# Graph convolutions, skip LSTM and batch-normalised hidden layers on 16 batches

A Trainium2 kernel in raw Bass, and a series of changes to it. Each change is traced through the code, then its result is given.

Sixteen batches are handled in four rounds of four: two graph convolutions prepare LSTM input, the LSTM turns run on it, and the results of the round before are transposed, normalised, aggregated and put through a hidden layer. TensorE multiplies high and low float32r parts into PSUM banks, ScalarE applies activations and makes high parts, VectorE makes low parts, statistics and cell updates, and GpSimd applies the layer norms. SP loads `x` and spills `x1` and `z_ring` to DRAM. After the last round the twelve spilled batches are loaded back and joined with the four still in `z_ring` for two batch norms and the output layer. All order between engines comes from hand-placed counting semaphores, most of whose thresholds in the rounds grow with the round number through `at`.

## The inputs

The reference program's inputs, by name, type and shape:

~~~text
x: float32 [16, 512, 128]
adj: float32 [512, 512]
L0_gnn_Wg0: float32 [128, 128]
L0_gnn_bg0: float32 [128]
L0_gnn_Wg1: float32 [128, 128]
L0_gnn_bg1: float32 [128]
L0_gnn_Wih: float32 [4, 512, 128]
L0_gnn_Whh: float32 [4, 512, 128]
L0_gnn_bih: float32 [4, 512]
L0_gnn_bhh: float32 [4, 512]
L1_gnn_W1: float32 [256, 128]
L1_gnn_b1: float32 [256]
L1_gnn_g1: float32 [256]
L1_gnn_be1: float32 [256]
L1_gnn_W2: float32 [128, 256]
L1_gnn_b2: float32 [128]
L1_gnn_g2: float32 [128]
L1_gnn_be2: float32 [128]
~~~

## The kernel

This version passes the check below. Parts that the changes do not touch are left out, as marked.

~~~python
import concourse.bass as bass
from concourse import mybir
from contextlib import ExitStack
F32 = mybir.dt.float32
F32R = mybir.dt.float32r
ALU = mybir.AluOpType
ACT = mybir.ActivationFunctionType
AX = mybir.AxisListType
EPS = 1e-5
P = 128
CHUNKS = 4
T = CHUNKS * P
BATCHES = 16
PER_ROUND = 4
ROUNDS = BATCHES // PER_ROUND
HALVES = 2
MAX_SKIP = 4
CHAINS = 2
I_GATE, F_GATE, G_GATE, O_GATE = range(4)
STEPS = [(1, 0, 0, 1), (1, 0, 1, 1)] + [(p, s, 0, 2) for p in range(2, MAX_SKIP + 1) for s in range(p)]
TURNS = [(chain, *step) for step in STEPS for chain in range(CHAINS)]
N_TURNS = len(TURNS)
def gates_of(step):
    return (I_GATE, G_GATE, O_GATE) if step == 0 else (F_GATE, I_GATE, G_GATE, O_GATE)
GATES_BEFORE = [0]
for _t in TURNS:
    GATES_BEFORE.append(GATES_BEFORE[-1] + len(gates_of(_t[2])))
N_GATES = GATES_BEFORE[-1]
LATER_BEFORE = [0]
for _t in TURNS:
    LATER_BEFORE.append(LATER_BEFORE[-1] + (_t[2] > 0))
N_LATER = LATER_BEFORE[-1]
GATE_BANKS = 6
assert N_GATES % GATE_BANKS == 0
END_ORDER = list(range(BATCHES - PER_ROUND, BATCHES)) + list(range(BATCHES - PER_ROUND))
AGG0, LIN0, LIN1, AGG1 = range(4)
N_PRE = 4 * PER_ROUND
T_ORDER = [CHAINS * 0, 2, 1, 3]
T_AT = {b: j for j, b in enumerate(T_ORDER)}
PRE_AFTER = [[] for _ in range(N_TURNS)]
POST_AFTER = [[] for _ in range(N_TURNS)]
# ... lines 42 to 56 left out
def at(r, per_round, more):
    return r * per_round + more
def later(r, more):
    return not isinstance(r, int) or r > 0 or more > 0
def g_count(r, b):
    return 8 * (b // 2) + 7 + b % 2 if isinstance(r, int) and r == 0 else at(r, N_PRE, 4 * b + 4)
def build(nc, x, adj, Wg0, bg0, Wg1, bg1, Wih, Whh, bih, bhh, W1, b1, g1, be1, W2, b2, g2, be2, out):
    x_rows = x.rearrange("b (p c) d -> b p (c d)", c=CHUNKS)
    out_rows = out.rearrange("b (p c) d -> b p (c d)", c=CHUNKS)
    z_dram = nc.dram_tensor("z_spill", (BATCHES, P, HALVES * T), F32).ap()
    x1_dram = nc.dram_tensor("x1_spill", (BATCHES, P, T), F32).ap()
    whole = ExitStack()
    main = ExitStack()
    with whole:
        def sb(name, shape, dt=F32, ctx=whole):
            return ctx.enter_context(nc.sbuf_tensor(name, shape, dt))
        def pair(name, shape, ctx=whole):
            return [sb(f"{name}_{part}", shape, F32R, ctx) for part in ("hi", "lo")]
        def sem(name):
            return whole.enter_context(nc.semaphore(name))
# ... lines 77 to 135 left out
        gate_ps = [whole.enter_context(nc.psum_tensor(f"gate_ps{i}", [P, T], F32)) for i in range(GATE_BANKS)]
        pre_ps = whole.enter_context(nc.psum_tensor("pre_ps", [P, T], F32))
        post_ps = whole.enter_context(nc.psum_tensor("post_ps", [P, T], F32))
        def f32(ap):
            return ap.bitcast(F32)
# ... lines 141 to 146 left out
        wg_hi, wg_ready = sem("wg_hi"), sem("wg_ready")
        fix_part, fix_ready, deg_mm, deg_part, deg_ready = (
            sem("fix_part"), sem("fix_ready"), sem("deg_mm"), sem("deg_part"), sem("deg_ready"))
        dinv_ready, dscale_ready, dinv_mm, hat_part, hat_ready = (
            sem("dinv_ready"), sem("dscale_ready"), sem("dinv_mm"), sem("hat_part"), sem("hat_ready"))
        gates_mm, gates_act = sem("gates_mm"), sem("gates_act")
        fc_done, ig_done, cell_ready, tanh_ready = sem("fc_done"), sem("ig_done"), sem("cell_ready"), sem("tanh_ready")
        h_done, h_hi_done, h_lo_done = sem("h_done"), sem("h_hi_done"), sem("h_lo_done")
        xpre_in = [sem(f"xpre_in{i}") for i in range(2)]
        pre_stats, pre_y, pre_nhi, pre_nlo = (sem(f"pre_{n}") for n in ("stats", "y", "nhi", "nlo"))
        pre_mm, pre_hi, pre_lo = sem("pre_mm"), sem("pre_hi"), sem("pre_lo")
        x1_in = [sem(f"x1_in{i}") for i in range(PER_ROUND)]
        x1_out = [sem(f"x1_out{i}") for i in range(PER_ROUND)]
        z_out = [sem(f"z_out{i}") for i in range(PER_ROUND)]
        turn_mm, x1_ready = sem("turn_mm"), sem("x1_ready")
        post_stats, post_y, post_nhi, post_nlo = (sem(f"post_{n}") for n in ("stats", "y", "nhi", "nlo"))
        agg_mm, agg_hi, agg_lo = sem("agg_mm"), sem("agg_hi"), sem("agg_lo")
        hid_mm, z_ready, z_stats = sem("hid_mm"), sem("z_ready"), sem("z_stats")
        z_in = [sem(f"z_in{i}") for i in range(BATCHES - PER_ROUND)]
        x1b_in = sem("x1b_in")
        bn1_mv, bn1_var, bn1_rstd, bn1_scale, bn1_part, bn1_ready = (
            sem(f"bn1_{n}") for n in ("mv", "var", "rstd", "scale", "part", "ready"))
        bn2_mv, bn2_var, bn2_rstd, bn2_scale, bn2_part, bn2_ready = (
            sem(f"bn2_{n}") for n in ("mv", "var", "rstd", "scale", "part", "ready"))
        t_dve, t_pool, hid_hi, hid_lo, out_mm, z2_ready, z2_stats = (
# ... lines 172 to 174 left out
        BANKS = ([("adj", c) for c in range(CHUNKS)] + [("vec", 0), ("rowsum", 0)]
                 + [("wih", p) for p in range(MAX_SKIP)] + [("whh", p) for p in range(MAX_SKIP - 1)] + [("wlin", 0)])
        BANK_AT = {kind_i: k for k, kind_i in enumerate(BANKS)}
        PROLOGUE = [("bank", k) for k in range(4)] + [("bank", 4), ("bank", 5)]
# ... lines 179 to 186 left out
        def pre_number(b, k):
            return 8 * (b // 2) + 2 * k + b % 2
        def z_end(b):
            return z_back[:, b, :] if b < BATCHES - PER_ROUND else z_ring[:, b - (BATCHES - PER_ROUND), :]
        def pre_parts(k, b, ps, i):
            if k == AGG0:
                return [part[:, :] for part in agg[i]], ps[:, :], ACT.Copy
            if k == LIN0:
                return [part[:, :, :] for part in h1[i]], ps[:, :].rearrange("h (p c) -> h c p", c=CHUNKS), ACT.Relu
            if k == LIN1:
                return [part[:, :, :].rearrange("p c h -> p (c h)") for part in u1[i]], ps[:, :], ACT.Copy
            return [part[:, b, :] for part in lstm_in], ps[:, :], ACT.Relu
        block = whole.enter_context(nc.Block())
        @block.gpsimd
        def _(pool):
            nc.gpsimd.memset(ident[:, :], 0.0).then_inc(consts_ready, 1)
            pool.wait_ge(consts_ready, 1)
            nc.gpsimd.affine_select(out=ident[:, :], in_=ident[:, :], compare_op=ALU.not_equal, fill=1.0,
                                    base=0, pattern=[[-1, P]], channel_multiplier=1).then_inc(consts_ready, 1)
            nc.gpsimd.memset(f32(ones_r[:, :]), 1.0)
            for tile, value in ((minus_half, -0.5), (minus_one, -1.0), (eps, EPS)):
                nc.gpsimd.memset(tile[:, :], value)
            nc.gpsimd.memset(f32(bg0_row[:, :]), 0.0)
            nc.gpsimd.memset(f32(bg1_row[:, :]), 0.0)
            nc.gpsimd.memset(f32(rowsum_row[:, :]), 0.0)
            nc.gpsimd.memset(ones_f[:, :], 1.0).then_inc(consts_ready, 1)
            def layer_norm(n, y, src, mv, ln, stats, ready):
                pool.wait_ge(stats, n + 1)
                nc.gpsimd.tensor_tensor(ln[:, 0, :], mv[:, :, 1], eps[:, :], ALU.add)
                nc.gpsimd.tensor_tensor(ln[:, 2, :], mv[:, :, 0], minus_one[:, :], ALU.mult)
                nc.gpsimd.drain()
                nc.gpsimd.tensor_tensor(ln[:, 1, :], ln[:, 0, :], minus_half[:, :], ALU.pow)
                nc.gpsimd.drain()
                for c in range(CHUNKS):
                    last = nc.gpsimd.tensor_scalar(y[:, c * P:(c + 1) * P], src[:, c * P:(c + 1) * P],
                                                   ln[:, 2, c:c + 1], ln[:, 1, c:c + 1], ALU.add, ALU.mult)
                last.then_inc(ready, 1)
            def norm_pre(n, b):
                layer_norm(n, x_pre[:, b % 2, :], x_pre[:, b % 2, :], mv_pre, ln_pre,
                           pre_stats, pre_y)
            def norm_post(n, b):
                layer_norm(n, y_post, x1[:, b, :], mv_post, ln_post, post_stats, post_y)
            for kind, b in PROLOGUE:
                if kind == "norm":
                    norm_pre(b, b)
            def round_(r, pre, post):
                for n in range(N_TURNS):
                    if pre:
                        for kind, b in PRE_AFTER[n]:
                            if kind == "stats":
                                norm_pre(at(r, PER_ROUND, PER_ROUND + b), b)
# ... lines 238 to 241 left out
                    if isinstance(r, int) and r == 0 and n == 2:
                        pool.wait_ge(deg_ready, 1)
                        nc.gpsimd.tensor_tensor(dinv[:, :], deg[:, :], minus_half[:, :], ALU.pow)\
                            .then_inc(dinv_ready, 1)
# ... lines 246 to 249 left out
            for b in range(PER_ROUND):
                norm_post((ROUNDS - 1) * PER_ROUND + b, b)
            def batch_norm(bn, var, rstd):
                nc.gpsimd.tensor_tensor(bn[:, 3, :], bn[:, 2, :], minus_half[:, 0:bn.shape[2]], ALU.pow)\
                    .then_inc(rstd, 1)
            pool.wait_ge(bn1_var, 1)
            batch_norm(bn1, bn1_var, bn1_rstd)
            pool.wait_ge(bn1_ready, 1)
            for k, b in enumerate(END_ORDER):
                if b < BATCHES - PER_ROUND:
                    pool.wait_ge(z_in[b], 16)
                zz = z_end(b)[:, T:2 * T]
                nc.gpsimd.tensor_scalar(zz, zz, bn1[:, 4, 1:2], bn1[:, 5, 1:2], ALU.mult, ALU.add)\
                    .then_inc(t_pool, 1)
            pool.wait_ge(bn2_var, 1)
            batch_norm(bn2, bn2_var, bn2_rstd)
            pool.wait_ge(bn2_ready, 1)
            for k, b in enumerate(END_ORDER):
                if k % 3 == 2:
                    zz = z_end(b)
                    nc.gpsimd.tensor_scalar(zz[:, T:2 * T], zz[:, 0:T], bn2[:, 4, 0:1], bn2[:, 5, 0:1],
                                            ALU.mult, ALU.add).then_inc(y_pool, 1)
        @block.sync
        def _(sp):
            for b in range(PER_ROUND):
                sp.sem_inc(z_out[b], 16)
            sp.dma_start(adj_raw[:, :, :], adj.rearrange("(c p) s -> p c s", p=P)).then_inc(adj_in, 16)
            sp.dma_start(x_pre[:, 0, :], x_rows[0]).then_inc(xpre_in[0], 16)
            sp.dma_start(x_pre[:, 1, :], x_rows[1]).then_inc(xpre_in[1], 16)
            for p in range(MAX_SKIP):
                sp.dma_start(wih_raw[:, 4 * p:4 * p + 4, :], Wih[p].rearrange("(g h) d -> h g d", g=4))\
                    .then_inc(wih_in[p], 16)
            for p in range(1, MAX_SKIP):
                sp.dma_start(whh_raw[:, 4 * p:4 * p + 4, :], Whh[p].rearrange("(g h) d -> h g d", g=4))\
                    .then_inc(whh_in[p - 1], 16)
            def load_x_pre(n, b):
                sp.wait_ge(pre_nlo, n - 1)
                sp.dma_start(x_pre[:, b % 2, :], x_rows[n]).then_inc(xpre_in[b % 2], 16)
            load_x_pre(2, 2)
            load_x_pre(3, 3)
            sp.wait_ge(deg_mm, 1)
            sp.wait_ge(fix_ready, 1)
            def round_(r, pre, post):
                if pre:
                    load_x_pre(at(r, PER_ROUND, 4), 0)
                    load_x_pre(at(r, PER_ROUND, 5), 1)
                if post:
                    for j, b in enumerate(T_ORDER):
                        sp.wait_ge(x1_ready, at(r, PER_ROUND, j + 1 - PER_ROUND))
                        sp.dma_start(x1_dram[at(r, PER_ROUND, b - PER_ROUND)], x1[:, b, :]).then_inc(x1_out[b], 16)
                for b in range(PER_ROUND):
                    if pre and b < 2:
                        load_x_pre(at(r, PER_ROUND, 6 + b), 2 + b)
                    if post:
                        sp.wait_ge(x1_out[b], at(r, 16, 0))
                        sp.wait_ge(post_y, at(r, PER_ROUND, b + 1 - PER_ROUND))
                    sp.dma_start(x1[:, b, :], x_rows[at(r, PER_ROUND, b)]).then_inc(x1_in[b], 16)
                    if post:
                        sp.wait_ge(z_ready, at(r, 2 * PER_ROUND, 2 * b + 2 - 2 * PER_ROUND))
                        sp.dma_start(z_dram[at(r, PER_ROUND, b - PER_ROUND)], z_ring[:, b, :]).then_inc(z_out[b], 16)
            round_(0, True, False)
            with sp.Fori(1, ROUNDS - 1) as r:
                round_(r, True, True)
            round_(ROUNDS - 1, False, True)
            for b in T_ORDER:
                sp.wait_ge(x1_ready, (ROUNDS - 1) * PER_ROUND + T_AT[b] + 1)
                sp.dma_start(x1_dram[(ROUNDS - 1) * PER_ROUND + b], x1[:, b, :]).then_inc(x1_out[b], 16)
            sp.wait_ge(h_lo_done, ROUNDS * N_TURNS)
            for b in range(PER_ROUND):
                sp.wait_ge(z_out[b], 16 * ROUNDS)
            for b in range(BATCHES - PER_ROUND):
                sp.dma_start(z_back[:, b, :], z_dram[b]).then_inc(z_in[b], 16)
            for b in range(PER_ROUND):
                sp.wait_ge(x1_out[b], 16 * ROUNDS)
            sp.dma_start(x1_back[:, :, :], x1_dram.rearrange("b p n -> p b n")).then_inc(x1b_in, 16)
            for k, b in enumerate(END_ORDER):
                sp.wait_ge(fin_ready, k + 1)
                sp.dma_start(out_rows[b], x1_back[:, b, :]).then_inc(stored, 16)
            sp.wait_ge(stored, 16 * BATCHES)
        @block.scalar
        def _(act):
            act.dma_start(wg_raw[:, 0, :], Wg0).then_inc(wlin_in, 16)
            act.dma_start(wg_raw[:, 1, :], Wg1).then_inc(wlin_in, 16)
            act.dma_start(w1_raw, W1.rearrange("(a h) d -> h a d", a=HALVES)).then_inc(wlin_in, 16)
            act.dma_start(w2_raw, W2.rearrange("o (a h) -> o a h", a=HALVES)).then_inc(wlin_in, 16)
            act.dma_start(vec_rows[0:16, :], bih.rearrange("p (g h) -> (p g) h", g=4)).then_inc(small_in, 16)
            act.dma_start(bhh_rows[:, :], bhh.rearrange("p (g h) -> (p g) h", g=4)).then_inc(small_in, 16)
            for row, v in ((V_B1, b1), (V_G1, g1), (V_BE1, be1)):
                act.dma_start(vec_rows[row:row + 2, :], v.rearrange("(a h) -> a h", a=HALVES)).then_inc(small_in, 16)
            for row, v in ((V_B2, b2), (V_G2, g2), (V_BE2, be2), (V_BE2 + 1, be2)):
                act.dma_start(vec_rows[row:row + 1, :], v.rearrange("(a h) -> a h", a=1)).then_inc(small_in, 16)
            for i, v in enumerate((bg0, bg1)):
                act.dma_start(bias_rows[:, i, :], v.partition_broadcast(P)).then_inc(small_in, 16)
            act.wait_ge(wlin_in, 64)
            nc.scalar.activation(wg0[0][:, :], wg_raw[:, 0, :], ACT.Copy)
            nc.scalar.activation(wg1[0][:, :], wg_raw[:, 1, :], ACT.Copy).then_inc(wg_hi, 1)
            act.wait_ge(small_in, 11 * 16)
            act.wait_ge(consts_ready, 3)
            for row in (0, 32, 64):
                nc.scalar.activation(bg0_row[row:row + 1, :], bias_rows[row:row + 1, 0, :], ACT.Copy)
# ... lines 350 to 354 left out
            def bank_hi(k):
                kind, i = BANKS[k]
                act.wait_ge(setup_mm, k + 1)
                ps = gate_ps[k % GATE_BANKS]
                if kind == "adj":
# ... lines 360 to 379 left out
                last.then_inc(setup_hi, 1)
            def normed(n, y, dst, ready, done):
                act.wait_ge(ready, n + 1)
                nc.scalar.activation(dst[0][:, :, :].rearrange("p c d -> p (c d)"), y, ACT.Relu).then_inc(done, 1)
            def pre_unit(k, q, b, ps, i):
                act.wait_ge(pre_mm, q + 1)
                dst, src, func = pre_parts(k, b, ps, i)
                nc.scalar.activation(dst[0], src, func).then_inc(pre_hi, 1)
            for kind, i in PROLOGUE:
                if kind == "bank":
                    bank_hi(i)
                elif kind == "norm":
                    normed(i, x_pre[:, i % 2, :], nrm[i % 2], pre_y, pre_nhi)
                else:
                    pre_unit(kind, pre_number(i, kind), i, (pre_ps, post_ps)[i % 2], i % 2)
            def hid_out(rho, b, half, ps, spilled):
                act.wait_ge(hid_mm, at(rho, 2 * PER_ROUND, 2 * b + half + 1))
                if spilled:
                    act.wait_ge(z_out[b], at(rho, 16, 16))
                nc.scalar.activation(z_ring[:, b, half * T:(half + 1) * T], ps[:, :], ACT.Identity,
                                     bias=vec[:, V_B1 + half:V_B1 + half + 1]).then_inc(z_ready, 1)
            def agg_out(rho, b, ps, i):
                act.wait_ge(agg_mm, at(rho, PER_ROUND, b + 1))
                nc.scalar.activation(agg[i][0][:, :], ps[:, :], ACT.Copy).then_inc(agg_hi, 1)
            def round_(r, pre, post):
                first_post = isinstance(r, int) and r == 1
                for n, (chain, p, step, sub, nb) in enumerate(TURNS):
                    size = nb * (T // p)
                    if later(r, n - CHAINS + 1):
                        if not (isinstance(r, int) and r == 0 and n < CHAINS):
                            act.wait_ge(h_lo_done, at(r, N_TURNS, n - CHAINS + 1))
                    for j, g in enumerate(gates_of(step)):
                        k = GATES_BEFORE[n] + j
                        act.wait_ge(gates_mm, at(r, N_GATES, k + 1))
                        nc.scalar.activation(gate[:, chain, g, 0:size], gate_ps[k % GATE_BANKS][:, 0:size],
                                             ACT.Tanh if g == G_GATE else ACT.Sigmoid,
                                             bias=gate_bias[:, 4 * (p - 1) + g:4 * (p - 1) + g + 1])\
                            .then_inc(gates_act, 1)
                    act.wait_ge(cell_ready, at(r, N_TURNS, n + 1))
                    nc.scalar.activation(gate[:, chain, G_GATE, 0:size], cell[:, chain, 0:size], ACT.Tanh)\
                        .then_inc(tanh_ready, 1)
# ... lines 421 to 447 left out
            for k, b in enumerate(END_ORDER):
                def z2_out(k):
                    act.wait_ge(out_mm, k + 1)
                    nc.scalar.activation(z_end(END_ORDER[k])[:, 0:T], gate_ps[k % GATE_BANKS][:, :], ACT.Identity,
                                         bias=vec[:, V_B2:V_B2 + 1]).then_inc(z2_ready, 1)
                act.wait_ge(t_dve, k + 1)
                act.wait_ge(t_pool, k + 1)
                if k >= 2:
                    act.wait_ge(out_mm, k - 1)
                nc.scalar.activation(hid[k % 2][0][:, :, :].rearrange("p a t -> p (a t)"), z_end(b), ACT.Relu)\
                    .then_inc(hid_hi, 1)
                if k >= 1:
                    z2_out(k - 1)
            z2_out(BATCHES - 1)
            act.wait_ge(bn2_ready, 1)
            for k, b in enumerate(END_ORDER):
                if k % 3 != 2:
# ... lines 465 to 468 left out
        def _(dve):
            def low(dst, src, hi, relu=False):
                if relu:
                    return nc.vector.scalar_tensor_tensor(out=dst, in0=src, scalar=0.0, in1=f32(hi),
                                                          op0=ALU.max, op1=ALU.subtract)
                return nc.vector.tensor_tensor(dst, src, f32(hi), ALU.subtract)
# ... lines 475 to 483 left out
            def bank_lo(k):
# ... lines 485 to 504 left out
                        last = low(lo, ps[:, 2 * n * P:2 * (n + 1) * P], hi)
                last.then_inc(setup_lo, 1)
            def stats(src, bn, mv, ready):
                for c in range(CHUNKS):
                    nc.vector.bn_stats(bn[:, c, :], src[:, c * P:(c + 1) * P])
                nc.vector.drain()
                for c in range(CHUNKS):
                    last = nc.vector.bn_aggr(mv[:, c, :], bn[:, c, :])
                last.then_inc(ready, 1)
            def stats_pre(rho, b):
                dve.wait_ge(xpre_in[b % 2], at(rho, 32, 16 * (b // 2 + 1)))
                stats(x_pre[:, b % 2, :], bn_pre, mv_pre, pre_stats)
            def stats_post(rho, b):
                dve.wait_ge(x1_ready, at(rho, PER_ROUND, T_AT[b] + 1))
                stats(x1[:, b, :], bn_post, mv_post, post_stats)
            def normed(n, y, dst, hi_done, done):
                dve.wait_ge(hi_done, n + 1)
                hi, lo = (part[:, :, :].rearrange("p c d -> p (c d)") for part in dst)
                low(lo, y, hi, relu=True).then_inc(done, 1)
            def pre_unit(k, q, b, ps, i):
                dve.wait_ge(pre_hi, q + 1)
                dst, src, func = pre_parts(k, b, ps, i)
                low(dst[1], src, dst[0], relu=func == ACT.Relu).then_inc(pre_lo, 1)
            for kind, i in PROLOGUE:
                if kind == "bank":
# ... lines 530 to 534 left out
                            last = nc.vector.tensor_tensor(deg_fix[:, c, :], adj_raw[:, c, c * P:(c + 1) * P],
                                                           ident[:, :], ALU.mult)
                        last.then_inc(fix_part, 1)
                        dve.wait_ge(fix_part, 1)
                        for c in range(CHUNKS):
                            last = nc.vector.tensor_tensor(deg_fix[:, c, :], ident[:, :], deg_fix[:, c, :],
                                                           ALU.subtract)
                        last.then_inc(fix_ready, 1)
                elif kind == "norm":
                    stats_pre(0, i)
                    normed(i, x_pre[:, i % 2, :], nrm[i % 2], pre_nhi, pre_nlo)
                else:
                    pre_unit(kind, pre_number(i, kind), i, (pre_ps, post_ps)[i % 2], i % 2)
            def turned(rho, b, ps):
                dve.wait_ge(turn_mm, at(rho, PER_ROUND, T_AT[b] + 1))
                dve.wait_ge(x1_in[b], at(rho, 16, 16))
                nc.vector.tensor_tensor(x1[:, b, :], ps[:, :], x1[:, b, :], ALU.add).then_inc(x1_ready, 1)
            def agg_out(rho, b, ps, i):
                dve.wait_ge(agg_hi, at(rho, PER_ROUND, b + 1))
                low(agg[i][1][:, :], ps[:, :], agg[i][0][:, :]).then_inc(agg_lo, 1)
            def hid_stats(rho, b, half):
                dve.wait_ge(z_ready, at(rho, 2 * PER_ROUND, 2 * b + half + 1))
                nc.vector.bn_stats(stats1[:, half, at(rho, PER_ROUND, b), :],
                                   z_ring[:, b, half * T:(half + 1) * T]).then_inc(z_stats, 1)
# ... lines 559 to 593 left out
            def round_(r, pre, post):
                for n, (chain, p, step, sub, nb) in enumerate(TURNS):
# ... lines 596 to 602 left out
                    if step > 0:
                        m = LATER_BEFORE[n]
                        dve.wait_ge(gates_act, at(r, N_GATES, k + 1))
                        nc.vector.tensor_tensor(c_, f_, c_, ALU.mult).then_inc(fc_done, 1)
                        dve.wait_ge(gates_act, at(r, N_GATES, k + 3))
                        nc.vector.tensor_tensor(i_, i_, g_, ALU.mult).then_inc(ig_done, 1)
                        dve.wait_ge(fc_done, at(r, N_LATER, m + 1))
                        dve.wait_ge(ig_done, at(r, N_LATER, m + 1))
                        nc.vector.tensor_tensor(c_, c_, i_, ALU.add).then_inc(cell_ready, 1)
                    else:
                        dve.wait_ge(gates_act, at(r, N_GATES, k + 2))
                        nc.vector.tensor_tensor(c_, i_, g_, ALU.mult).then_inc(cell_ready, 1)
                    dve.wait_ge(tanh_ready, at(r, N_TURNS, n + 1))
                    if step == p - 1:
                        def tokens(part):
                            return part[:, b0:b0 + nb, step:windows * p:p]
# ... lines 619 to 625 left out
                    dve.wait_ge(h_done, at(r, N_TURNS, n + 1))
                    nc.vector.tensor_copy(hi, h).then_inc(h_hi_done, 1)
                    dve.wait_ge(h_hi_done, at(r, N_TURNS, n + 1))
                    low(lo, h, hi).then_inc(h_lo_done, 1)
                    if isinstance(r, int) and r == 0:
                        hat_steps(n)
                    if pre:
                        for kind, b in PRE_AFTER[n]:
                            if kind == "stats":
                                stats_pre(r + 1, b)
                            elif kind == "norm":
                                normed(at(r, PER_ROUND, PER_ROUND + b), x_pre[:, b % 2, :], nrm[0], pre_nhi, pre_nlo)
                            else:
                                pre_unit(kind, at(r, N_PRE, N_PRE + 4 * b + kind), b, pre_ps, 0)
                    if post:
                        rho = r - 1
                        for kind, b in POST_AFTER[n]:
                            if kind == "turn":
                                turned(rho, b, post_ps)
                            elif kind == "stats":
                                stats_post(rho, b)
                            elif kind == "norm":
                                normed(at(rho, PER_ROUND, b), y_post[:, :], nrm[1], post_nhi, post_nlo)
                            elif kind == "agg":
                                agg_out(rho, b, post_ps, 1)
                            else:
                                hid_stats(rho, b, int(kind[-1]))
            round_(0, True, False)
            with dve.Fori(1, ROUNDS - 1) as r:
                round_(r, True, True)
            round_(ROUNDS - 1, False, True)
            rho = ROUNDS - 1
            for b in T_ORDER:
                turned(rho, b, (pre_ps, post_ps)[T_AT[b] % 2])
            stats_post(rho, 0)
            normed(rho * PER_ROUND, y_post[:, :], nrm[0], post_nhi, post_nlo)
            for b in range(PER_ROUND):
                if b + 1 < PER_ROUND:
                    stats_post(rho, b + 1)
                agg_out(rho, b, gate_ps[b % 2], b % 2)
                if b + 1 < PER_ROUND:
                    normed(rho * PER_ROUND + b + 1, y_post[:, :], nrm[(b + 1) % 2], post_nhi, post_nlo)
                for half in range(HALVES):
                    hid_stats(rho, b, half)
            def batch_norm(groups, bn, gamma, beta, mv, var, rstd, scale, part, ready):
                for a, group in enumerate(groups):
                    last = nc.vector.bn_aggr(bn[:, 0:2, a], group)
                last.then_inc(mv, 1)
                dve.wait_ge(mv, 1)
                nc.vector.tensor_scalar(bn[:, 2, :], bn[:, 1, :], EPS, None, ALU.add).then_inc(var, 1)
                dve.wait_ge(rstd, 1)
                nc.vector.tensor_tensor(bn[:, 4, :], bn[:, 3, :], gamma, ALU.mult).then_inc(scale, 1)
                dve.wait_ge(scale, 1)
                nc.vector.tensor_tensor(bn[:, 5, :], bn[:, 0, :], bn[:, 4, :], ALU.mult).then_inc(part, 1)
                dve.wait_ge(part, 1)
                nc.vector.tensor_tensor(bn[:, 5, :], beta, bn[:, 5, :], ALU.subtract).then_inc(ready, 1)
            dve.wait_ge(z_stats, 2 * BATCHES)
            batch_norm([stats1[:, a, :, :].rearrange("p b s -> p (b s)") for a in range(HALVES)], bn1,
# ... lines 684 to 686 left out
            def hid_t(k):
                b = END_ORDER[k]
                if b < BATCHES - PER_ROUND:
                    dve.wait_ge(z_in[b], 16)
                zz = z_end(b)[:, 0:T]
                nc.vector.tensor_scalar(zz, zz, bn1[:, 4, 0:1], bn1[:, 5, 0:1], ALU.mult, ALU.add).then_inc(t_dve, 1)
            def z2_stat(k):
                dve.wait_ge(z2_ready, k + 1)
                nc.vector.bn_stats(stats2[:, k, :], z_end(END_ORDER[k])[:, 0:T]).then_inc(z2_stats, 1)
# ... lines 696 to 715 left out
        def _(pe):
            def product(ps, w, m, start, stop):
                nc.tensor.matmul(ps, w[0], m[0], start=start, stop=False)
                nc.tensor.matmul(ps, w[1], m[0], start=False, stop=False)
                return nc.tensor.matmul(ps, w[0], m[1], start=False, stop=stop)
            def bank(k):
# ... lines 722 to 741 left out
                elif kind in ("wih", "whh"):
                    pe.wait_ge((wih_in if kind == "wih" else whh_in)[i], 16)
                    for g in range(4):
                        if kind == "wih" and i == 0 and g == F_GATE:
# ... lines 746 to 753 left out
            def pre_unit(k, b, done, l, ps, i):
                if not isinstance(done, int) or done > 0:
                    pe.wait_ge(pre_lo, done)
                if k == AGG0:
                    pe.wait_ge(pre_nlo, l)
                    for c in range(CHUNKS):
                        last = product(ps[:, :], [part[:, c, :] for part in nrm[i]],
                                       [part[:, c, :] for part in adj_t], c == 0, c == CHUNKS - 1)
                elif k == LIN0:
                    nc.tensor.matmul(ps[:, :], bg0_row[:, :], rowsum_row[:, :], start=True, stop=False)
                    last = product(ps[:, :], [part[:, :] for part in wg0], [part[:, :] for part in agg[i]], False, True)
                elif k == LIN1:
                    nc.tensor.matmul(ps[:, :], ones_r[:, :], bg1_row[:, :], start=True, stop=False)
                    for c in range(CHUNKS):
                        last = product(ps[:, c * P:(c + 1) * P], [part[:, c, :] for part in h1[i]],
                                       [part[:, :] for part in wg1], False, c == CHUNKS - 1)
                else:
                    for c in range(CHUNKS):
                        last = product(ps[:, :], [part[:, c, :] for part in u1[i]],
                                       [part[:, c, :] for part in adj_t], c == 0, c == CHUNKS - 1)
                last.then_inc(pre_mm, 1)
# ... lines 775 to 784 left out
            def turn(b, ps):
                for c in range(CHUNKS):
                    last = nc.tensor.transpose(ps[:, c * P:(c + 1) * P], h32[:, b, c::CHUNKS], ident[:, :])
                last.then_inc(turn_mm, 1)
            def agg_mms(n, ps, i):
                pe.wait_ge(post_nlo, n + 1)
                for c in range(CHUNKS):
                    last = product(ps[:, :], [part[:, c, :] for part in nrm[i]], [part[:, c, :] for part in hat],
                                   c == 0, c == CHUNKS - 1)
                last.then_inc(agg_mm, 1)
            def hid_mms(half, ps, i):
                product(ps[:, :], [part[:, half, :] for part in w1], [part[:, :] for part in agg[i]], True, True)\
                    .then_inc(hid_mm, 1)
# ... lines 798 to 815 left out
            def round_(r, pre, post):
                for n, (chain, p, step, sub, nb) in enumerate(TURNS):
# ... lines 818 to 827 left out
                    for j, g in enumerate(gates_of(step)):
                        k = GATES_BEFORE[n] + j
                        if later(r, k - GATE_BANKS + 1):
                            pe.wait_ge(gates_act, at(r, N_GATES, k - GATE_BANKS + 1))
                        ps = gate_ps[k % GATE_BANKS][:, 0:size].rearrange("p (b w) -> p b w", b=nb)
                        last = product(ps, [part[:, p - 1, g, :] for part in wih], inputs, True, step == 0)
# ... lines 834 to 843 left out
                                pre_unit(kind, b, at(r, N_PRE, N_PRE + 4 * b + kind),
                                         at(r, PER_ROUND, PER_ROUND + b + 1), pre_ps, 0)
                    if post:
                        rho = r - 1
                        for kind, b in POST_AFTER[n]:
                            if kind == "turn":
                                j = T_AT[b]
                                if j > 0:
                                    pe.wait_ge(x1_ready, at(rho, PER_ROUND, j))
                                else:
                                    pe.wait_ge(gates_act, at(r, N_GATES, 1))
                                pe.wait_ge(h_lo_done, at(r, N_TURNS, 0))
                                turn(b, post_ps)
                            elif kind == "agg":
                                if b == 0:
                                    pe.wait_ge(x1_ready, at(rho, PER_ROUND, PER_ROUND))
                                else:
                                    pe.wait_ge(z_ready, at(rho, 2 * PER_ROUND, 2 * b))
                                if b == 0:
                                    pe.wait_ge(hat_part, 5 * CHUNKS)
# ... lines 864 to 867 left out
                            elif kind == "hid1":
                                pe.wait_ge(z_ready, at(rho, 2 * PER_ROUND, 2 * b + 1))
                                hid_mms(1, post_ps, 1)
            round_(0, True, False)
# ... lines 872 to 874 left out
            rho = ROUNDS - 1
            pe.wait_ge(h_lo_done, ROUNDS * N_TURNS)
            pe.wait_ge(z_ready, 2 * PER_ROUND * rho)
            for b in T_ORDER:
                if T_AT[b] >= 2:
                    pe.wait_ge(x1_ready, rho * PER_ROUND + T_AT[b] - 1)
                turn(b, (pre_ps, post_ps)[T_AT[b] % 2])
            pe.wait_ge(gates_act, ROUNDS * N_GATES)
            agg_mms(rho * PER_ROUND, gate_ps[0], 0)
            for b in range(PER_ROUND):
# ... lines 885 to 889 left out
                for half in range(HALVES):
                    if 2 * b + half >= 4:
                        pe.wait_ge(z_ready, 2 * PER_ROUND * rho + 2 * b + half - 3)
                    hid_mms(half, gate_ps[2 + (2 * b + half) % 4], b % 2)
            pe.wait_ge(z_ready, 2 * BATCHES)
            for k in range(BATCHES):
                pe.wait_ge(hid_lo, k + 1)
# ... lines 897 to 914 left out
_INS = ['x', 'adj'] + ['L0_gnn_' + n for n in ('Wg0', 'bg0', 'Wg1', 'bg1', 'Wih', 'Whh', 'bih', 'bhh')] \
    + ['L1_gnn_' + n for n in ('W1', 'b1', 'g1', 'be1', 'W2', 'b2', 'g2', 'be2')]
def kernel(**inputs):
# ... lines 918 to 922 left out
    for name in _INS:
        a = np.ascontiguousarray(inputs[name])
        arrays[f"in_{name}"] = a
        args.append(nc.dram_tensor(f"in_{name}", a.shape, mybir.dt.from_np(a.dtype), kind="ExternalInput").ap())
    out = nc.dram_tensor("out", inputs["x"].shape, F32, kind="ExternalOutput").ap()
# ... lines 928 to 931 left out
~~~

## The check

Each version is built for the chip and then run in the instruction-level simulator with its race detector on. The run must end, and the outputs must be finite and agree with the reference within bounds. A version can fail by a data race (a PSUM bank conflict among them), a semaphore race, a deadlock, NaN or inf, wrong values, a read of memory that it has not written, or a refusal by the build. The simulator fills memory that was never written with NaN and refuses most reads of bytes that still belong to an earlier tile.

## Change 1, to the kernel above

~~~diff
--- before.py
+++ after.py
@@ -210,8 +210,10 @@
             nc.gpsimd.memset(f32(bg1_row[:, :]), 0.0)
             nc.gpsimd.memset(f32(rowsum_row[:, :]), 0.0)
             nc.gpsimd.memset(ones_f[:, :], 1.0).then_inc(consts_ready, 1)
-            def layer_norm(n, y, src, mv, ln, stats, ready):
+            def layer_norm(n, y, src, mv, ln, stats, ready, after):
                 pool.wait_ge(stats, n + 1)
+                for sem_, value in after:
+                    pool.wait_ge(sem_, value)
                 nc.gpsimd.tensor_tensor(ln[:, 0, :], mv[:, :, 1], eps[:, :], ALU.add)
                 nc.gpsimd.tensor_tensor(ln[:, 2, :], mv[:, :, 0], minus_one[:, :], ALU.mult)
                 nc.gpsimd.drain()
@@ -223,9 +225,10 @@
                 last.then_inc(ready, 1)
             def norm_pre(n, b):
                 layer_norm(n, x_pre[:, b % 2, :], x_pre[:, b % 2, :], mv_pre, ln_pre,
-                           pre_stats, pre_y)
+                           pre_stats, pre_y, [])
             def norm_post(n, b):
-                layer_norm(n, y_post, x1[:, b, :], mv_post, ln_post, post_stats, post_y)
+                layer_norm(n, y_post, x1[:, b, :], mv_post, ln_post, post_stats, post_y,
+                           [(post_nlo, n)] if not isinstance(n, int) or n > 0 else [])
             for kind, b in PROLOGUE:
                 if kind == "norm":
                     norm_pre(b, b)
~~~

The change adds a parameter `after` to `layer_norm`, through which `norm_post(n)` also waits for `post_nlo` to reach n before GpSimd starts, while `norm_pre` passes an empty list. Two things are to be checked: whether VectorE can raise `post_nlo` to n without needing anything `norm_post(n)` produces, and whether `post_nlo` at n means every earlier read of `y_post` has finished.

VectorE's `normed` runs `dve.wait_ge(hi_done, n + 1)` and then a `low` that raises `post_nlo`. The increment that brings `post_nlo` to n belongs to norm n − 1. It needs `post_nhi` at n, which ScalarE raises after `post_y` is n, and `post_y` reaches n at the end of `norm_post(n - 1)`, earlier in GpSimd's program. In the printed tail `stats_post` for norm n also stands behind `normed` for norm n − 1 on VectorE. The kernel above passes without the new wait, so in the loop too its older waits already put the write of norm n behind that read. No step asks for `post_y` at n + 1, so the wait closes no circle; for n = 0 the list is empty or, where n is a loop expression, asks for a count of 0, which a fresh semaphore already meets.

`y_post` is a single buffer. GpSimd's `tensor_scalar` calls write it, ScalarE's `normed` reads it into the high part, and VectorE's `low` reads it again. The Trainium skill's page "PSUM — Partial Sum Buffer" states that an increment attached to an engine instruction fires on completion. `post_nlo` at n therefore means n finished VectorE reads, each behind its own `post_nhi`, hence n finished ScalarE reads. The next write of `y_post` follows both.

Verdict: it passes the check.

Result: the version passed the check.

## Change 2, to the kernel above

~~~diff
--- before.py
+++ after.py
@@ -395,7 +395,7 @@
             def hid_out(rho, b, half, ps, spilled):
                 act.wait_ge(hid_mm, at(rho, 2 * PER_ROUND, 2 * b + half + 1))
                 if spilled:
-                    act.wait_ge(z_out[b], at(rho, 16, 16))
+                    act.wait_ge(z_out[b], at(rho, 16, 0))
                 nc.scalar.activation(z_ring[:, b, half * T:(half + 1) * T], ps[:, :], ACT.Identity,
                                      bias=vec[:, V_B1 + half:V_B1 + half + 1]).then_inc(z_ready, 1)
             def agg_out(rho, b, ps, i):
~~~

The change lowers by 16 the `z_out[b]` count for which `hid_out` waits before writing `z_ring`, and leaves the initial `sem_inc` and SP's final wait alone. Two things are to be checked: whether the `hid_out` calls after the loop write `z_ring` only after the last spill has read it, and whether `z_out[b]` at 16·rho, `sem_inc` included, implies the previous round's store is complete.

Each `z_out[b]` begins with 16 from `sem_inc` and gains 16 from each of SP's stores in r = 1, 2 and 3, which makes 64. For rho = 3, after the loop, `at(rho, 16, 0)` is 48: the `sem_inc` and two stores. The last spill is the third store, so the count in `hid_out` does not include it. SP's wait for `16 * ROUNDS` does, but it holds SP's own later transfers, not `hid_out`.

In the rounds, from rho = 1 on, 16·rho likewise stands for the `sem_inc` and rho − 1 stores. Take b = 3 and rho = 2. The `sem_inc` and the store of rho = 0 make 32. In r = 2 SP waits for `z_ready` at 16 and issues the store of rho = 1, which reads `z_ring[:, 3, :]` and takes `z_out[3]` to 48 when it completes. In r = 3 ScalarE's wait for 32 passes without that store, and the activation overwrites the same columns. `turned` waits for `x1_in[3]` at 48, but SP issues that load before the store. Read and write of `z_ring` are unordered, which is a data race.

Verdict: it fails with a data race.

Result: the version failed with a data race.

~~~text
RaceCondition: Single-core race (core 0)
WRITE(z_ring) without proper synchronization with prior op READ(z_ring) that updates z_out3 to 48, but this WRITE only waited on z_out3 >= 32. The prior op is SDMA packets on HWDGE queue of SP (qSPDynamicHW) engines 0,1,2,3,4,5,6,7,8,9,10,11,12,13,14,15 (#51 on engine 0).
Prior Instruction I-541 :  SP DMACopy out=[dt.float32@z_spill_set:R[SP_tmp_539][[1024, 128], [1, 1024]], R64[SP_bcreg1_lo:SP_bcreg1_hi]] in=[dt.float32@z_ring_set+3072:[[4096, 128], [1, 1024]], R64[SP_bcreg1_lo:SP_bcreg1_hi]] queue=qSPDynamicHW mode=Copy oob_is_err=True cce_op=AluOpType.bypass single_packet=False ant_dge_precooked=True  update:S[z_out3]+=16
[cut]
~~~

## Change 3, to the kernel above

~~~diff
--- before.py
+++ after.py
@@ -271,8 +271,6 @@
                                             ALU.mult, ALU.add).then_inc(y_pool, 1)
         @block.sync
         def _(sp):
-            for b in range(PER_ROUND):
-                sp.sem_inc(z_out[b], 16)
             sp.dma_start(adj_raw[:, :, :], adj.rearrange("(c p) s -> p c s", p=P)).then_inc(adj_in, 16)
             sp.dma_start(x_pre[:, 0, :], x_rows[0]).then_inc(xpre_in[0], 16)
             sp.dma_start(x_pre[:, 1, :], x_rows[1]).then_inc(xpre_in[1], 16)
@@ -316,7 +314,7 @@
                 sp.dma_start(x1_dram[(ROUNDS - 1) * PER_ROUND + b], x1[:, b, :]).then_inc(x1_out[b], 16)
             sp.wait_ge(h_lo_done, ROUNDS * N_TURNS)
             for b in range(PER_ROUND):
-                sp.wait_ge(z_out[b], 16 * ROUNDS)
+                sp.wait_ge(z_out[b], 16 * (ROUNDS - 1))
             for b in range(BATCHES - PER_ROUND):
                 sp.dma_start(z_back[:, b, :], z_dram[b]).then_inc(z_in[b], 16)
             for b in range(PER_ROUND):
@@ -395,7 +393,7 @@
             def hid_out(rho, b, half, ps, spilled):
                 act.wait_ge(hid_mm, at(rho, 2 * PER_ROUND, 2 * b + half + 1))
                 if spilled:
-                    act.wait_ge(z_out[b], at(rho, 16, 16))
+                    act.wait_ge(z_out[b], at(rho, 16, 0))
                 nc.scalar.activation(z_ring[:, b, half * T:(half + 1) * T], ps[:, :], ACT.Identity,
                                      bias=vec[:, V_B1 + half:V_B1 + half + 1]).then_inc(z_ready, 1)
             def agg_out(rho, b, ps, i):
~~~

The change removes SP's initial `sem_inc` of 16 on each `z_out[b]` and lowers by 16 both SP's final wait and the wait in `hid_out`. Two things are to be checked: whether `z_out[b]` at 16·rho, now raised by stores alone, covers every earlier read of `z_ring[:, b, :]`, and whether any wait on `z_out[b]` at count 0 is accepted and needs no earlier store.

SP's store of `z_ring[:, b, :]` runs in r = 1, 2 and 3, for rho = 0, 1 and 2, and adds 16 each time. With `sem_inc` gone, 16·rho is exactly the rho earlier stores. The store of rho waits for `z_ready` at 8·rho + 2b + 2, so it follows a `hid_out` that had already waited for 16·rho, and two stores never share a semaphore in flight. The Trainium skill's page "DMA: Bandwidth & Descriptors" gives the full 16 as the sign of completion. Another reader, `hid_stats`, precedes the next round's `turned` in VectorE's queue, and TensorE's first `agg` waits for `x1_ready` at 4·rho + 4 in the rounds, and after them for a `post_nlo` that VectorE raises behind `turned`. Both reads are covered.

`at(rho, 16, 0)` is 0 only for rho = 0. SP's `round_(0, True, False)` spills nothing, and the first spill waits for the `z_ready` that this `hid_out` raises. A fresh semaphore stands at 0, so a wait for at least 0 passes at once and needs no store. SP's final wait for `16 * (ROUNDS - 1)` = 48 equals the three stores.

Verdict: it passes the check.

Result: the version passed the check.

## Change 4, on top of change 1

~~~diff
--- before.py
+++ after.py
@@ -274,8 +274,6 @@
                                             ALU.mult, ALU.add).then_inc(y_pool, 1)
         @block.sync
         def _(sp):
-            for b in range(PER_ROUND):
-                sp.sem_inc(z_out[b], 16)
             sp.dma_start(adj_raw[:, :, :], adj.rearrange("(c p) s -> p c s", p=P)).then_inc(adj_in, 16)
             sp.dma_start(x_pre[:, 0, :], x_rows[0]).then_inc(xpre_in[0], 16)
             sp.dma_start(x_pre[:, 1, :], x_rows[1]).then_inc(xpre_in[1], 16)
@@ -319,7 +317,7 @@
                 sp.dma_start(x1_dram[(ROUNDS - 1) * PER_ROUND + b], x1[:, b, :]).then_inc(x1_out[b], 16)
             sp.wait_ge(h_lo_done, ROUNDS * N_TURNS)
             for b in range(PER_ROUND):
-                sp.wait_ge(z_out[b], 16 * ROUNDS)
+                sp.wait_ge(z_out[b], 16 * (ROUNDS - 1))
             for b in range(BATCHES - PER_ROUND):
                 sp.dma_start(z_back[:, b, :], z_dram[b]).then_inc(z_in[b], 16)
             for b in range(PER_ROUND):
@@ -398,7 +396,7 @@
             def hid_out(rho, b, half, ps, spilled):
                 act.wait_ge(hid_mm, at(rho, 2 * PER_ROUND, 2 * b + half + 1))
                 if spilled:
-                    act.wait_ge(z_out[b], at(rho, 16, 16))
+                    act.wait_ge(z_out[b], at(rho, 16, 0))
                 nc.scalar.activation(z_ring[:, b, half * T:(half + 1) * T], ps[:, :], ACT.Identity,
                                      bias=vec[:, V_B1 + half:V_B1 + half + 1]).then_inc(z_ready, 1)
             def agg_out(rho, b, ps, i):
@@ -514,11 +512,15 @@
                 for c in range(CHUNKS):
                     last = nc.vector.bn_aggr(mv[:, c, :], bn[:, c, :])
                 last.then_inc(ready, 1)
-            def stats_pre(rho, b):
+            def stats_pre(n, rho, b):
                 dve.wait_ge(xpre_in[b % 2], at(rho, 32, 16 * (b // 2 + 1)))
+                if not isinstance(n, int) or n > 0:
+                    dve.wait_ge(pre_y, n)
                 stats(x_pre[:, b % 2, :], bn_pre, mv_pre, pre_stats)
-            def stats_post(rho, b):
+            def stats_post(n, rho, b):
                 dve.wait_ge(x1_ready, at(rho, PER_ROUND, T_AT[b] + 1))
+                if not isinstance(n, int) or n > 0:
+                    dve.wait_ge(post_y, n)
                 stats(x1[:, b, :], bn_post, mv_post, post_stats)
             def normed(n, y, dst, hi_done, done):
                 dve.wait_ge(hi_done, n + 1)
@@ -544,7 +546,7 @@
                                                            ALU.subtract)
                         last.then_inc(fix_ready, 1)
                 elif kind == "norm":
-                    stats_pre(0, i)
+                    stats_pre(i, 0, i)
                     normed(i, x_pre[:, i % 2, :], nrm[i % 2], pre_nhi, pre_nlo)
                 else:
                     pre_unit(kind, pre_number(i, kind), i, (pre_ps, post_ps)[i % 2], i % 2)
@@ -635,7 +637,7 @@
                     if pre:
                         for kind, b in PRE_AFTER[n]:
                             if kind == "stats":
-                                stats_pre(r + 1, b)
+                                stats_pre(at(r, PER_ROUND, PER_ROUND + b), r + 1, b)
                             elif kind == "norm":
                                 normed(at(r, PER_ROUND, PER_ROUND + b), x_pre[:, b % 2, :], nrm[0], pre_nhi, pre_nlo)
                             else:
@@ -646,7 +648,7 @@
                             if kind == "turn":
                                 turned(rho, b, post_ps)
                             elif kind == "stats":
-                                stats_post(rho, b)
+                                stats_post(at(rho, PER_ROUND, b), rho, b)
                             elif kind == "norm":
                                 normed(at(rho, PER_ROUND, b), y_post[:, :], nrm[1], post_nhi, post_nlo)
                             elif kind == "agg":
@@ -660,11 +662,11 @@
             rho = ROUNDS - 1
             for b in T_ORDER:
                 turned(rho, b, (pre_ps, post_ps)[T_AT[b] % 2])
-            stats_post(rho, 0)
+            stats_post(rho * PER_ROUND, rho, 0)
             normed(rho * PER_ROUND, y_post[:, :], nrm[0], post_nhi, post_nlo)
             for b in range(PER_ROUND):
                 if b + 1 < PER_ROUND:
-                    stats_post(rho, b + 1)
+                    stats_post(rho * PER_ROUND + b + 1, rho, b + 1)
                 agg_out(rho, b, gate_ps[b % 2], b % 2)
                 if b + 1 < PER_ROUND:
                     normed(rho * PER_ROUND + b + 1, y_post[:, :], nrm[(b + 1) % 2], post_nhi, post_nlo)
@@ -853,8 +855,8 @@
                                 j = T_AT[b]
                                 if j > 0:
                                     pe.wait_ge(x1_ready, at(rho, PER_ROUND, j))
-                                else:
-                                    pe.wait_ge(gates_act, at(r, N_GATES, 1))
+                                elif later(rho, 0):
+                                    pe.wait_ge(z_ready, at(rho, 2 * PER_ROUND, 0))
                                 pe.wait_ge(h_lo_done, at(r, N_TURNS, 0))
                                 turn(b, post_ps)
                             elif kind == "agg":
~~~

The change drops the `z_out` pre-increment and lowers its two waits, makes `stats_pre` and `stats_post` wait on `pre_y` and `post_y`, and moves the first `turn`'s wait from `gates_act` to `z_ready`. Two things are to be checked: whether all earlier readers of `post_ps` have finished when that `turn` writes it, and whether `z_out[b]` at 16·rho covers every earlier `z_ring` store.

`hid_out` reads the hidden products from `post_ps` and raises `z_ready`, 8 times a round. `hid_mms` consumes both parts of `agg[1]`, so the `agg_out` reads come earlier, and a round's first `agg` waits through `x1_ready` for all four `turned` reads. `z_ready` at 8·rho thus closes round rho − 1. For rho = 0 the odd prologue units and, in round 0, the products behind `deg_mm` and `dinv_mm` used the bank: VectorE reads the units after `dve.wait_ge(pre_hi, q + 1)` and the products within round 0, and `pe.wait_ge(h_lo_done, at(r, N_TURNS, 0))` names work behind those reads in VectorE's FIFO queue. The bank is free each time.

Only the stores in r = 1, 2 and 3 raise `z_out[b]`, so 16·rho is the rho earlier stores and 48 is all three. Store rho waits for `z_ready` at 8·rho + 2b + 2, behind the write that waited for 16·rho, so stores on one semaphore never overlap.

The waits for `pre_y` and `post_y` at n ask for norm n − 1, whose statistics VectorE has issued. The starting version rewrites `mv_pre` and `mv_post` without these waits and passed, so its order already puts statistics n behind the norm n − 1 that reads them; in the printed tail `normed` n − 1, which needs that norm's output, stands before statistics n. The waits therefore hold nothing back that was free before.

Verdict: it passes the check.

Result: the version passed the check.

## Change 5, on top of change 4

~~~diff
--- before.py
+++ after.py
@@ -274,6 +274,8 @@
                                             ALU.mult, ALU.add).then_inc(y_pool, 1)
         @block.sync
         def _(sp):
+            for b in range(PER_ROUND):
+                sp.sem_inc(z_out[b], 16)
             sp.dma_start(adj_raw[:, :, :], adj.rearrange("(c p) s -> p c s", p=P)).then_inc(adj_in, 16)
             sp.dma_start(x_pre[:, 0, :], x_rows[0]).then_inc(xpre_in[0], 16)
             sp.dma_start(x_pre[:, 1, :], x_rows[1]).then_inc(xpre_in[1], 16)
@@ -317,7 +319,7 @@
                 sp.dma_start(x1_dram[(ROUNDS - 1) * PER_ROUND + b], x1[:, b, :]).then_inc(x1_out[b], 16)
             sp.wait_ge(h_lo_done, ROUNDS * N_TURNS)
             for b in range(PER_ROUND):
-                sp.wait_ge(z_out[b], 16 * (ROUNDS - 1))
+                sp.wait_ge(z_out[b], 16 * ROUNDS)
             for b in range(BATCHES - PER_ROUND):
                 sp.dma_start(z_back[:, b, :], z_dram[b]).then_inc(z_in[b], 16)
             for b in range(PER_ROUND):
~~~

The change restores SP's initial `sem_inc` of 16 on each `z_out[b]` and raises SP's final wait to `16 * ROUNDS`, leaving `hid_out` waiting at `at(rho, 16, 0)`. Two things are to be checked: whether `hid_out`'s count still implies that the previous store of `z_ring[:, b, :]` is complete, and whether SP's final count equals the `sem_inc` plus all the stores.

`sem_inc` puts `z_out[3]` at 16 before any store. SP's store in r = 1 (rho = 0) takes it to 32, and the store in r = 2 (rho = 1) takes it to 48. `hid_out` for rho = 2 waits for 16·2 = 32. In the version it starts from, 32 meant two stores; now it means the `sem_inc` and one.

The order of events at b = 3 follows. In r = 2 SP sees `z_ready` at 16 and issues the store that reads 1,024 columns of `z_ring[:, 3, :]`. In r = 3 ScalarE tests `z_out[3]` for 32, a count that needs only the store of r = 1, and writes the first 512 columns. The wait for `hid_mm` adds no order: its inputs go back to `x1_in[3]` at 48, a load SP issues just before the store. The overwrite can meet the unfinished read, a data race on `z_ring`.

SP's final wait is `16 * ROUNDS` = 64, and 16 + 3·16 = 64, so that count is right. It comes after the rounds and holds SP's reload of `z_back`, not ScalarE's writes.

Verdict: it fails with a data race.

Result: the version failed with a data race.

~~~text
RaceCondition: Single-core race (core 0)
WRITE(z_ring) without proper synchronization with prior op READ(z_ring) that updates z_out3 to 48, but this WRITE only waited on z_out3 >= 32. The prior op is SDMA packets on HWDGE queue of SP (qSPDynamicHW) engines 0,1,2,3,4,5,6,7,8,9,10,11,12,13,14,15 (#51 on engine 0).
Prior Instruction I-555 :  SP DMACopy out=[dt.float32@z_spill_set:R[SP_tmp_553][[1024, 128], [1, 1024]], R64[SP_bcreg1_lo:SP_bcreg1_hi]] in=[dt.float32@z_ring_set+3072:[[4096, 128], [1, 1024]], R64[SP_bcreg1_lo:SP_bcreg1_hi]] queue=qSPDynamicHW mode=Copy oob_is_err=True cce_op=AluOpType.bypass single_packet=False ant_dge_precooked=True  update:S[z_out3]+=16
[cut]
~~~
